# Start-up reordering: the query projection runs ahead of the first value tiles, with split Wq loads and a new order of the early weight and context groups

A Trainium2 kernel in raw Bass, reviewed for correctness before it was run.

## The reference

~~~python
import numpy as np
import jax
import jax.numpy as jnp
def _softmax(x, axis=-1):
    return jax.nn.softmax(x, axis=axis)
def _gelu(x):
    return jax.nn.gelu(x, approximate=True)
def _silu(x):
    return jax.nn.silu(x)
def _sigmoid(x):
    return jax.nn.sigmoid(x)
def _layernorm(x, axis=-1, eps=1e-05):
    m = jnp.mean(x, axis=axis, keepdims=True)
    v = jnp.var(x, axis=axis, keepdims=True)
    return (x - m) / jnp.sqrt(v + eps)
def _scatter_add(tgt, idx, src, axis=0):
    return tgt.at[idx].add(src)
def _segment_sum(src, seg, n):
    return jax.ops.segment_sum(src, seg, n)
kernel_name = 'mk_perceiver_d1_seqx_r2_c2c347'
def setup_inputs(seed: int=0):
    np.random.seed(seed)
    _w = jnp.asarray
    def _rec_inputs():
        import jax
        import jax.numpy as jnp
        _rk = jax.random.key(seed)
        x = 7.22e-05 + 1 * jax.random.normal(jax.random.fold_in(_rk, 1), (8, 128, 512), jnp.float32)
        _lenS = 128 - jax.random.randint(jax.random.fold_in(_rk, 7), (8,), 0, max(1, 128 // 4) + 1, jnp.int32)
        _lenS2 = 2048 - jax.random.randint(jax.random.fold_in(_rk, 8), (8,), 0, max(1, 2048 // 4) + 1, jnp.int32)
        _ctx_768P = jax.random.normal(jax.random.fold_in(_rk, 11), (8, 16, 384), jnp.float32)
        _ctx_768c = jax.random.dirichlet(jax.random.fold_in(_rk, 511), 0.3 * jnp.ones((16,), jnp.float32), (8, 2048))
        _ctx_768t = jnp.einsum('bsk,bkd->bsd', _ctx_768c, _ctx_768P)
        _ctx_768t = _ctx_768t * jax.lax.rsqrt(jnp.mean(jnp.square(_ctx_768t)) + 1e-12) * 0.953939
        ctx_768 = -0.000191848 + 0.999787 * (_ctx_768t + 0.3 * jax.random.normal(jax.random.fold_in(_rk, 611), (8, 2048, 384), jnp.float32))
        return (x, ctx_768)
    x, ctx_768 = _rec_inputs()
    def _L0_xattn_setup():
        import jax, jax.numpy as jnp
        import numpy as np
        HEADS = 8
        DIM_HEAD = 64
        SCALE = DIM_HEAD ** (-0.5)
        key = jax.random.key(seed)
        ks = jax.random.split(key, 7)
        B, Nq, Nc = (4, 1024, 1024)
        Dq, Dc = (512, 384)
        inner = HEADS * DIM_HEAD
        x = jax.random.normal(ks[0], (B, Nq, Dq), dtype=jnp.float32)
        context = jax.random.normal(ks[1], (B, Nc, Dc), dtype=jnp.float32)
        Wq = jax.random.normal(ks[2], (Dq, inner), dtype=jnp.float32) * Dq ** (-0.5)
        Wk = jax.random.normal(ks[3], (Dc, inner), dtype=jnp.float32) * Dc ** (-0.5)
        Wv = jax.random.normal(ks[4], (Dc, inner), dtype=jnp.float32) * Dc ** (-0.5)
        Wo = jax.random.normal(ks[5], (inner, Dq), dtype=jnp.float32) * inner ** (-0.5)
        bo = jax.random.normal(ks[6], (Dq,), dtype=jnp.float32) * 0.01
        return {'x': x, 'context': context, 'Wq': Wq, 'Wk': Wk, 'Wv': Wv, 'Wo': Wo, 'bo': bo}
    _L0_xattn_all = _L0_xattn_setup()
    _L0_xattn_in = {k: v for k, v in _L0_xattn_all.items() if k in ('Wq', 'Wk', 'Wv', 'Wo', 'bo')}
    del _L0_xattn_all
    def _L0_attn_setup():
        import jax, jax.numpy as jnp
        import numpy as np
        B, T, D = (8, 1024, 512)
        K_SIZE = 512
        key = jax.random.key(seed)
        ks = jax.random.split(key, 4)
        s = 0.02
        return {'minibatch': jax.random.normal(ks[0], (B, T, D), dtype=jnp.float32), 'Wq': jax.random.normal(ks[1], (D, K_SIZE), dtype=jnp.float32) * s, 'bq': jnp.zeros((K_SIZE,), dtype=jnp.float32), 'Wk': jax.random.normal(ks[2], (D, K_SIZE), dtype=jnp.float32) * s, 'bk': jnp.zeros((K_SIZE,), dtype=jnp.float32), 'Wv': jax.random.normal(ks[3], (D, D), dtype=jnp.float32) * s, 'bv': jnp.zeros((D,), dtype=jnp.float32)}
    _L0_attn_all = _L0_attn_setup()
    _L0_attn_in = {k: v for k, v in _L0_attn_all.items() if k in ('Wq', 'bq', 'Wk', 'bk', 'Wv', 'bv')}
    del _L0_attn_all
    def _L0_ffn_setup():
        import jax, jax.numpy as jnp
        import numpy as np
        EXP_W, MAN_W = (4, 3)
        EXP_MAC, MAN_MAC = (5, 10)
        B, S, D = (8, 1024, 512)
        H = 4 * D
        def float_quantize(x, exp, man):
            bias = 2 ** (exp - 1) - 1
            min_exp = 1 - bias
            max_val = (2.0 - 2.0 ** (-man)) * 2.0 ** bias
            ax = jnp.abs(x)
            e = jnp.floor(jnp.log2(jnp.where(ax > 0, ax, 1.0)))
            e = jnp.maximum(e, float(min_exp))
            scale = jnp.exp2(e - man)
            q = jnp.round(x / scale) * scale
            q = jnp.where(jnp.abs(q) > max_val, jnp.sign(x) * jnp.inf, q)
            return jnp.where(ax == 0, x, q)
        key = jax.random.key(seed)
        k = jax.random.split(key, 5)
        return {'x': jax.random.normal(k[0], (B, S, D), dtype=jnp.float32), 'w1': jax.random.normal(k[1], (H, D), dtype=jnp.float32) * 0.02, 'b1': jax.random.normal(k[2], (H,), dtype=jnp.float32) * 0.02, 'w2': jax.random.normal(k[3], (D, H), dtype=jnp.float32) * 0.02, 'b2': jax.random.normal(k[4], (D,), dtype=jnp.float32) * 0.02}
    _L0_ffn_all = _L0_ffn_setup()
    _L0_ffn_in = {k: v for k, v in _L0_ffn_all.items() if k in ('w1', 'b1', 'w2', 'b2')}
    del _L0_ffn_all
    return {'x': x, 'ctx_768': ctx_768, 'L0_xattn_Wq': _L0_xattn_in['Wq'], 'L0_xattn_Wk': _L0_xattn_in['Wk'], 'L0_xattn_Wv': _L0_xattn_in['Wv'], 'L0_xattn_Wo': _L0_xattn_in['Wo'], 'L0_xattn_bo': _L0_xattn_in['bo'], 'L0_attn_Wq': _L0_attn_in['Wq'], 'L0_attn_bq': _L0_attn_in['bq'], 'L0_attn_Wk': _L0_attn_in['Wk'], 'L0_attn_bk': _L0_attn_in['bk'], 'L0_attn_Wv': _L0_attn_in['Wv'], 'L0_attn_bv': _L0_attn_in['bv'], 'L0_ffn_w1': _L0_ffn_in['w1'], 'L0_ffn_b1': _L0_ffn_in['b1'], 'L0_ffn_w2': _L0_ffn_in['w2'], 'L0_ffn_b2': _L0_ffn_in['b2']}
def reference(x, ctx_768, L0_xattn_Wq, L0_xattn_Wk, L0_xattn_Wv, L0_xattn_Wo, L0_xattn_bo, L0_attn_Wq, L0_attn_bq, L0_attn_Wk, L0_attn_bk, L0_attn_Wv, L0_attn_bv, L0_ffn_w1, L0_ffn_b1, L0_ffn_w2, L0_ffn_b2):
    import jax
    import jax.numpy as jnp
    def _L0_xattn_ref(x, context, Wq, Wk, Wv, Wo, bo):
        import jax, jax.numpy as jnp
        import numpy as np
        HEADS = 8
        DIM_HEAD = 64
        SCALE = DIM_HEAD ** (-0.5)
        B, Nq, _ = x.shape
        q = (x @ Wq).reshape(B, Nq, HEADS, DIM_HEAD)
        k = (context @ Wk).reshape(B, context.shape[1], HEADS, DIM_HEAD)
        v = (context @ Wv).reshape(B, context.shape[1], HEADS, DIM_HEAD)
        sim = jnp.einsum('bihd,bjhd->bhij', q, k) * SCALE
        attn = jax.nn.softmax(sim, axis=-1)
        out = jnp.einsum('bhij,bjhd->bihd', attn, v)
        out = out.reshape(B, Nq, HEADS * DIM_HEAD)
        return out @ Wo + bo
    def _L0_attn_ref(minibatch, Wq, bq, Wk, bk, Wv, bv):
        import jax, jax.numpy as jnp
        import numpy as np
        B, T, D = (8, 1024, 512)
        K_SIZE = 512
        queries = minibatch @ Wq + bq
        keys = minibatch @ Wk + bk
        values = minibatch @ Wv + bv
        logits = jnp.einsum('bik,bjk->bij', queries, keys)
        t = logits.shape[1]
        causal = jnp.triu(jnp.ones((t, t), dtype=bool), k=1)
        logits = jnp.where(causal[None, :, :], -jnp.inf, logits)
        sqrt_k = jnp.sqrt(jnp.asarray(Wq.shape[1], dtype=logits.dtype))
        probs = jax.nn.softmax(logits, axis=1) / sqrt_k
        read = jnp.einsum('bij,bjv->biv', probs, values)
        return minibatch + read
    def _L0_ffn_ref(x, w1, b1, w2, b2):
        import jax, jax.numpy as jnp
        import numpy as np
        EXP_W, MAN_W = (4, 3)
        EXP_MAC, MAN_MAC = (5, 10)
        B, S, D = (8, 1024, 512)
        H = 4 * D
        def float_quantize(x, exp, man):
            bias = 2 ** (exp - 1) - 1
            min_exp = 1 - bias
            max_val = (2.0 - 2.0 ** (-man)) * 2.0 ** bias
            ax = jnp.abs(x)
            e = jnp.floor(jnp.log2(jnp.where(ax > 0, ax, 1.0)))
            e = jnp.maximum(e, float(min_exp))
            scale = jnp.exp2(e - man)
            q = jnp.round(x / scale) * scale
            q = jnp.where(jnp.abs(q) > max_val, jnp.sign(x) * jnp.inf, q)
            return jnp.where(ax == 0, x, q)
        h = jax.nn.relu(jnp.einsum('bsd,hd->bsh', x, w1) + b1)
        hq = float_quantize(h, EXP_W, MAN_W)
        wq = float_quantize(w2, EXP_W, MAN_W)
        bq = float_quantize(b2, EXP_MAC, MAN_MAC)
        out = jnp.einsum('bsh,dh->bsd', hq, wq) + bq
        out = float_quantize(out, EXP_MAC, MAN_MAC)
        return out
    x = x + _L0_xattn_ref(_layernorm(x, axis=-1), ctx_768, L0_xattn_Wq, L0_xattn_Wk, L0_xattn_Wv, L0_xattn_Wo, L0_xattn_bo)
    x = x + _L0_attn_ref(_layernorm(x, axis=-1), L0_attn_Wq, L0_attn_bq, L0_attn_Wk, L0_attn_bk, L0_attn_Wv, L0_attn_bv)
    x = x + _L0_ffn_ref(_layernorm(x, axis=-1), L0_ffn_w1, L0_ffn_b1, L0_ffn_w2, L0_ffn_b2)
    return x
_drawn_inputs = setup_inputs
def setup_inputs(seed=0):
    import zlib
    import numpy as np
    out = dict(_drawn_inputs(seed))
    spreads = {'L0_attn_bq': (0.0, 0.8), 'L0_attn_bk': (0.0, 0.8), 'L0_attn_bv': (0.0, 0.8)}
    factors = {'L0_xattn_bo': 6.099,
     'L0_attn_Wq': 5.632,
     'L0_attn_Wk': 6.059,
     'L0_attn_Wv': 5.144,
     'L0_ffn_b1': 8.0,
     'L0_ffn_b2': 6.262}
    for name, (base, spread) in spreads.items():
        noise = np.random.default_rng([zlib.crc32(name.encode()), seed]).standard_normal(out[name].shape)
        drawn = base * np.exp(spread * noise) if base else spread * noise
        out[name] = jnp.asarray(drawn.astype(out[name].dtype))
    for name, factor in factors.items():
        out[name] = (out[name] * factor).astype(out[name].dtype)
    return out
~~~

## The kernel before

This version passed the check below.

Parts that the change does not touch are left out, as marked.

~~~python
import concourse.bass as bass
from concourse import mybir
from contextlib import ExitStack
F32 = mybir.dt.float32
F32R = mybir.dt.float32r
F16 = mybir.dt.float16
BF16 = mybir.dt.bfloat16
F8 = mybir.dt.float8e4
ALU = mybir.AluOpType
ACT = mybir.ActivationFunctionType
AX = mybir.AxisListType.X
RMAX = bass.bass_isa.ReduceOp.max
P = 128
B, T, D = 8, 128, 512
S, DC = 2048, 384
HEADS, DH = 8, 64
PAIRS = HEADS // 2
QUARTERS = 4
QW = S // QUARTERS
JT = QW // P
NJ = S // P
CC = DC // P
DCH = D // P
H = 4 * D
HC = H // P
VW = 2 * DH + 2
SCALE = DH ** -0.5
SHIFT = 10.0
V_SCALE = 16.0
EPS = 1e-5
MASKED = -3.0e38
# ... lines 32 to 40 left out
def perceiver_kernel(nc, x, ctx_t, xwq, xwk, xwv, xwo, xbo, awq, abq, awk, abk, awv, abv,
# ... lines 42 to 71 left out
    selfw, end2 = place(nc, base, [
        ("wo_h", [P, DCH, D], F32R), ("wo_l", [P, DCH, D], F32R),
        ("aq_h", [P, DCH, D], F32R), ("aq_l", [P, DCH, D], F32R),
        ("ak_h", [P, DCH, D], F32R), ("ak_l", [P, DCH, D], F32R),
        ("av_h", [P, DCH, D], F32R), ("av_l", [P, DCH, D], F32R),
        ("raw2", [P, 3, D], F32),
    ])
    assert end2 <= late_base
    last, end3 = place(nc, late_base, [
        ("xr", [P, B, D], F32), ("at_h", [P, DCH, B * T], F32R), ("at_l", [P, DCH, B * T], F32R),
        ("q2", [P, DCH, B * T], F32), ("k2", [P, DCH, B * T], F32), ("v2", [P, B, D], F32),
        ("logit", [P, 2, T], F32), ("prob", [P, 2, T], F32), ("probn", [P, 2, T], F32),
        ("nmax", [P, B], F32), ("psum_row", [P, B], F32), ("prec", [P, B], F32),
    ])
    ffn, end4 = place(nc, base, [
        ("w1_h", [P, 4, DCH, P], F32R), ("w1_l", [P, 4, DCH, P], F32R), ("raw3", [P, 4, DCH, P], F32),
        ("w2_b", [P, HC, D], BF16), ("raw4", [P, 2, D], F32), ("w2_8", [P, 2, D], F8),
        ("h_8", [P, 2, D], F8), ("y16", [P, 2, D], F16),
# ... lines 90 to 93 left out
    g = {**keep, **early, **va, **first, **cross, **selfw, **last, **ffn}
    (q_then_o, ident, causal, bo_row, bv_row, b2_row, bq_col, bk_col, b1_col, b2_half, stats, mean_var, rstd, exponent, token) = keep.values()
    (ctx_h, ctx_l, raw, wk_h, wk_l, wv_h, wv_l) = early.values()
    v = g["v"]
    (x_in, xt_h, xt_l, wq_raw, wq_h, wq_l) = first.values()
    st = [g["st0"], g["st1"]]
    p_h, p_l, k_h, k_l, qd_h, qd_l = (g[n] for n in ("p_h", "p_l", "k_h", "k_l", "qd_h", "qd_l"))
# ... lines 101 to 106 left out
    (w1_h, w1_l, raw3, w2_b, raw4, w2_8, h_8, y16) = ffn.values()
    def f32(ap):
        return ap.bitcast(F32)
    with ExitStack() as ctx:
        def psum(name, shape):
            return ctx.enter_context(nc.psum_tensor(name, shape, F32))
        def sem(name):
            return ctx.enter_context(nc.semaphore(name))
        kv_ps = [psum(f"kv_ps{i}", [P, 512]) for i in range(2)]
        s_ps = [psum(f"s_ps{i}", [P, 1024]) for i in range(2)]
        o_ps = [psum(f"o_ps{i}", [P, 512]) for i in range(2)]
        t_bank = [s_ps[i // 2][:, 512 * (i % 2):512 * (i % 2) + 512] for i in range(4)]
        const_ready = sem("const_ready")
        small_landed = sem("small_landed")
        x_landed = [sem(f"x_landed{r}") for r in range(B)]
        wq_landed = sem("wq_landed")
        wq_hi = sem("wq_hi")
        wq_ready = sem("wq_ready")
        norm_step = sem("norm_step")
        rstd_ready = sem("rstd_ready")
        eps_added = sem("eps_added")
        var_ready = sem("var_ready")
        xn_ready = sem("xn_ready")
        xt_filled = sem("xt_filled")
        xt_hi = sem("xt_hi")
        xt_ready = sem("xt_ready")
        q_filled = sem("q_filled")
        q_copied = sem("q_copied")
        raw_landed = [sem(f"raw_landed{c}") for c in range(CC)]
        raw_scaled = sem("raw_scaled")
        raw_hi = sem("raw_hi")
        raw_split = sem("raw_split")
        kv_filled = sem("kv_filled")
        kv_hi = sem("kv_hi")
        kv_split = sem("kv_split")
        v_ones = sem("v_ones")
        qd_zero = sem("qd_zero")
# ... lines 144 to 197 left out
        y_ready = sem("y_ready")
        out_stored = sem("out_stored")
        block = ctx.enter_context(nc.Block())
        def nq(b, p, q):
            return 16 * b + 4 * p + q
        def opening(b, p):
            return isinstance(b, int) and b == 0 and p == 0
        def v_at(b, p, q):
            return q if opening(b, p) else 2 * nq(b, p, q)
        def k_at(b, p, q):
            return QUARTERS + q if opening(b, p) else 2 * nq(b, p, q) + 1
        def v_bank(b, p, q):
            return kv_ps[q % 2 if opening(b, p) else 0]
        def k_bank(b, p, q):
            return kv_ps[q % 2 if opening(b, p) else 1]
        WV_GROUP, WK_GROUP = 0, 3
        def ctx_group(b, q):
            return (1, 2, 4, 5)[q] if isinstance(b, int) and b == 0 else 4 * b + 2 + q
        def before(b, p, back=1):
            return (b, p - back) if p >= back else (b - 1, p - back + PAIRS)
        def v_rows_of(p, q):
            j = 8 * (p % 2) + 2 * q
            return slice(j, j + 2), slice(4 * (p // 2), 4 * (p // 2) + 4)
        @block.sync
        def _(sp):
            def load_raw(c, src, g_at):
                if not (isinstance(g_at, int) and g_at == 0):
                    sp.wait_ge(raw_split, 3 * g_at + c - 2)
                sp.dma_start(raw[:, c, :], src).then_inc(raw_landed[c], 16)
            for c in range(CC):
                load_raw(c, xwv[c * P:(c + 1) * P, :], WV_GROUP)
            for q in range(QUARTERS):
                if ctx_group(0, q) == WK_GROUP + 1:
                    for c in range(CC):
                        load_raw(c, xwk[c * P:(c + 1) * P, :], WK_GROUP)
                for c in range(CC):
                    load_raw(c, ctx_t[0, q, c], ctx_group(0, q))
            with sp.Fori(1, B) as b:
                for q in range(QUARTERS):
                    for c in range(CC):
                        load_raw(c, ctx_t[b, q, c], ctx_group(b, q))
            sp.wait_ge(kv_filled, k_at(B - 1, 3, 3) + 1)
            for i in range(16):
                if i >= 3:
                    sp.wait_ge(raw2_split, i - 2)
                sp.dma_start(raw2[:, i % 3, :], w_dram[i // 4][(i % 4) * P:(i % 4 + 1) * P, :])\
                    .then_inc(raw2_landed[i % 3], 16)
                if i == 3:
                    sp.wait_ge(o_ready, B * PAIRS)
                    for r in range(B):
                        sp.dma_start(xr[:, r, :], x[r]).then_inc(xr_landed[r], 16)
            sp.wait_ge(mm2_filled, 24)
            for i in range(HC):
                if i >= 4:
                    sp.wait_ge(w1_split, i - 3)
                sp.dma_start(raw3[:, i % 4, :, :], w1_t[i]).then_inc(raw3_landed[i % 4], 16)
                if i >= 2:
                    sp.wait_ge(w2_q8, i - 1)
                sp.dma_start(raw4[:, i % 2, :], w2_t[i * P:(i + 1) * P, :]).then_inc(raw4_landed[i % 2], 16)
            for r in range(B):
                sp.wait_ge(y_ready, r + 1)
                sp.dma_start(out[r], xr[:, r, :]).then_inc(out_stored, 16)
            sp.wait_ge(out_stored, 16 * B)
        @block.tensor
        def _(pe):
            def three_passes(acc, lefts, rights, n):
                (lh, ll), (rh, rl) = lefts, rights
                todo = [(lh, rh, c) for c in range(n)] + [(ll, rh, c) for c in range(n)] + [(lh, rl, c) for c in range(n)]
                for i, (a, m, c) in enumerate(todo):
                    mm = pe.matmul(acc, a(c), m(c), start=(i == 0), stop=(i == len(todo) - 1))
                return mm
            def k_quarter(b, p, q):
                if opening(b, p):
                    pe.wait_ge(raw_split, 3 * max(ctx_group(b, q), WK_GROUP) + 3)
                elif p == 0 and q:
                    pe.wait_ge(raw_split, 3 * ctx_group(b, q) + 3)
                if not (opening(b, p) and q < 2):
                    pe.wait_ge(kv_split, k_at(b, p, q) - 1)
                cols = slice(p * P, p * P + P)
                three_passes(k_bank(b, p, q)[:, :],
                             (lambda c: wk_h[:, c, cols], lambda c: wk_l[:, c, cols]),
                             (lambda c: ctx_h[:, q, c, :], lambda c: ctx_l[:, q, c, :]), CC).then_inc(kv_filled, 1)
            def v_tiles(b, p, q):
                if p == 0 and q % 2 == 0 and (opening(b, p) or q == 0):
                    pe.wait_ge(raw_split, 3 * ctx_group(b, q // 2) + 3)
                if not (opening(b, p) and q < 2):
                    pe.wait_ge(kv_split, v_at(b, p, q) - 1)
                tiles, heads = v_rows_of(p, q)
                cols = slice(heads.start * DH, heads.stop * DH)
                for j in (tiles.start, tiles.start + 1):
                    rows = slice(j % JT * P, j % JT * P + P)
                    half = (j - tiles.start) * 256
                    mm = three_passes(v_bank(b, p, q)[:, half:half + 256],
# ... lines 291 to 293 left out
            def s_quarter(b, p, q):
                n = nq(b, p, q)
                pe.wait_ge(kv_split, k_at(b, p, q) + 1)
                if q == 0:
                    pe.wait_ge(qd_ready, 4 * b + p + 1)
                if not (isinstance(n, int) and n < 2):
                    pe.wait_ge(s_staged, n - 1)
                for j in range(JT):
                    rows = slice(j * P, j * P + P)
                    mm = three_passes(s_ps[q % 2][:, j * 256:j * 256 + 256],
                                      (lambda c: k_h[:, q % 2, rows], lambda c: k_l[:, q % 2, rows]),
                                      (lambda c: qd_h[:, p, :], lambda c: qd_l[:, p, :]), 1)
                mm.then_inc(s_filled, 1)
            def pv_quarter(b, p, q):
                pe.wait_ge(p_ready, nq(b, p, q) + 1)
                for h in range(2):
                    for j in range(q * JT, q * JT + JT):
                        acc, rows = o_ps[p % 2], slice(h * T, h * T + T)
                        pe.matmul(acc[:, h * VW:h * VW + VW], p_h[:, j, rows], v[:, j, 2 * p + h, :],
                                  start=(j == 0 and h == 0), stop=False, skip_group_check=True)
                        mm = pe.matmul(acc[:, h * VW:h * VW + DH + 1], p_l[:, j, rows], v[:, j, 2 * p + h, 0:DH + 1],
                                       start=False, stop=(j == NJ - 1), skip_group_check=True)
                mm.then_inc(pv_done, 1)
            for q in range(QUARTERS):
                v_tiles(0, 0, q)
            pe.wait_ge(const_ready, 5)
            for r in range(B):
                pe.wait_ge(xn_ready, r + 1)
                if r >= 4:
                    pe.wait_ge(xt_ready, r - 3)
                for c in range(DCH):
                    mm = pe.transpose(t_bank[r % 4][:, c * P:c * P + P], x_in[:, r, c * P:c * P + P], ident[:, :])
                mm.then_inc(xt_filled, 1)
            pe.wait_ge(wq_ready, DCH)
            for i in range(8):
                half, p = i // 4, i % 4
                pe.wait_ge(xt_ready, 4 * half + 4)
                if i >= 2:
                    pe.wait_ge(q_copied, i - 1)
                else:
                    pe.wait_ge(kv_split, QUARTERS)
                three_passes(kv_ps[i % 2][:, :],
                             (lambda c: wq_h[:, c, p * P:p * P + P], lambda c: wq_l[:, c, p * P:p * P + P]),
                             (lambda c: xt_h[:, c, half * 512:half * 512 + 512],
                              lambda c: xt_l[:, c, half * 512:half * 512 + 512]), DCH).then_inc(q_filled, 1)
            pe.wait_ge(q_copied, 8)
            def stage(b, p):
                prev, prev2 = before(b, p), before(b, p, 2)
                begun = not (isinstance(b, int) and b == 0)
                for q in range(QUARTERS):
                    if not opening(b, p):
                        v_tiles(b, p, q)
                    k_quarter(b, p, q)
                    if q:
                        s_quarter(b, p, q - 1)
                    elif begun or p >= 1:
                        s_quarter(*prev, 3)
                    if q < 3 and (begun or p >= 2):
                        pv_quarter(*prev2, q + 1)
                    if q == 3 and (begun or p >= 1):
                        pv_quarter(*prev, 0)
            stage(0, 0)
# ... lines 356 to 364 left out
            for q in (1, 2, 3):
                pv_quarter(B - 1, 2, q)
            for q in range(QUARTERS):
                pv_quarter(B - 1, 3, q)
            def transposes(i, src):
                if i >= 2:
                    pe.wait_ge(tr_split, i - 1)
                for c in range(DCH):
                    mm = pe.transpose(kv_ps[i % 2][:, c * P:c * P + P], src[:, i % B, c * P:c * P + P], ident[:, :])
                mm.then_inc(tr_filled, 1)
# ... lines 375 to 378 left out
            for r in range(B):
                pe.wait_ge(tr_split, r + 1)
                if r >= 2:
                    pe.wait_ge(x1_ready, r - 1)
                rows = slice(r * P, r * P + P)
                three_passes(o_ps[r % 2][:, :], (lambda c: at_h[:, c, rows], lambda c: at_l[:, c, rows]),
                             (lambda c: w_h[0][:, c, :], lambda c: w_l[0][:, c, :]), DCH).then_inc(acc_filled, 1)
                if r >= 2:
                    pe.wait_ge(xn2_ready, r - 1)
# ... lines 388 to 411 left out
            def logits(b):
# ... lines 413 to 417 left out
                rows = slice(b * P, b * P + P)
                for c in range(DCH):
                    mm = pe.matmul(kv_ps[0][:, 0:T], k2[:, c, rows], q2[:, c, rows], start=(c == 0), stop=(c == DCH - 1))
                mm.then_inc(logit_filled, 1)
            def read(b):
                pe.wait_ge(probn_ready, b + 1)
                pe.wait_ge(mm2_copied_v, b + 1)
                if b >= 2:
                    pe.wait_ge(x2_ready, b - 1)
                else:
                    pe.wait_ge(x1_ready, B)
                pe.matmul(o_ps[b % 2][:, :], probn[:, b % 2, :], v2[:, b, :], start=True, stop=True).then_inc(read_filled, 1)
# ... lines 430 to 445 left out
            for i in range(HC):
                pe.wait_ge(w1_split, i + 1)
                for half in range(2):
# ... lines 449 to 451 left out
                    if m >= 4:
                        pe.wait_ge(h_q8, m - 3)
                    rows = slice(half * 512, half * 512 + 512)
                    three_passes(t_bank[m % 4], (lambda c: w1_h[:, i % 4, c, :], lambda c: w1_l[:, i % 4, c, :]),
                                 (lambda c: at_h[:, c, rows], lambda c: at_l[:, c, rows]), DCH).then_inc(h_filled, 1)
            pe.wait_ge(h_ready, 2 * HC)
            pe.wait_ge(w2_ready, HC)
            for r in range(B):
                if r >= 2:
                    pe.wait_ge(y_q16, r - 1)
                for i in range(HC):
                    mm = pe.matmul(o_ps[r % 2][:, :], hq[:, i, r * P:r * P + P], w2_b[:, i, :],
                                   start=(i == 0), stop=(i == HC - 1))
                mm.then_inc(y_filled, 1)
        @block.scalar
        def _(act):
            for r in range(B):
                act.dma_start(x_in[:, r, :], x[r]).then_inc(x_landed[r], 16)
            act.dma_start(wq_raw[:, :, :], xwq.rearrange("(c p) n -> p c n", p=P)).then_inc(wq_landed, 16)
            for row, src in ((bo_row, xbo), (bv_row, abv), (b2_row, b2)):
                act.dma_start(row[:, :], src.rearrange("(a n) -> a n", a=1).broadcast_to([P, D]))\
                    .then_inc(small_landed, 16)
            for col, src in ((bq_col, abq), (bk_col, abk), (b1_col, b1)):
                act.dma_start(col[:, :], src).then_inc(small_landed, 16)
            def k_high(b, p, q):
                act.wait_ge(kv_filled, k_at(b, p, q) + 1)
                act.activation(k_h[:, q % 2, :], k_bank(b, p, q)[:, :], ACT.Copy).then_inc(kv_hi, 1)
            def v_high(b, p, q):
                act.wait_ge(kv_filled, v_at(b, p, q) + 1)
                tiles, heads = v_rows_of(p, q)
                act.activation(v[:, tiles, heads, 0:DH],
                               v_bank(b, p, q)[:, :].rearrange("p (j h d) -> p j h d", j=2, d=DH), ACT.Copy).then_inc(kv_hi, 1)
            def stage_scores(b, p, q):
                act.wait_ge(s_filled, nq(b, p, q) + 1)
# ... lines 486 to 491 left out
            def weights_high(b, p, q):
                act.wait_ge(exp_done, nq(b, p, q) + 1)
                if not (isinstance(b, int) and b == 0 and p == 0):
                    act.wait_ge(pv_done, nq(b, p, q) - 3)
                act.activation(p_h[:, JT * q:JT * q + JT, :], st[p % 2][:, JT * q:JT * q + JT, :], ACT.Copy)\
                    .then_inc(ph_act, 1)
            def q_high(b, p):
                if not (isinstance(b, int) and b == 0):
                    act.wait_ge(s_filled, nq(b, p, 3) - 15)
                for h in range(2):
                    rows = slice(h * DH, h * DH + DH)
                    ins = act.activation(qd_h[rows, p, h * T:h * T + T], q_then_o[rows, b, p * P:p * P + P], ACT.Copy)
                ins.then_inc(qd_hi, 1)
            def o_copy(b, p):
                act.wait_ge(pv_done, nq(b, p, 3) + 1)
                act.activation(o_raw[:, p % 2, :, :], o_ps[p % 2][:, 0:2 * VW].rearrange("p (h d) -> p h d", h=2),
                               ACT.Copy).then_inc(o_copied, 1)
            for q in range(QUARTERS):
                v_high(0, 0, q)
            for r in range(B):
                act.wait_ge(xt_filled, r + 1)
                act.activation(xt_h[:, :, r * P:r * P + P], t_bank[r % 4].rearrange("p (c n) -> p c n", c=DCH),
                               ACT.Copy).then_inc(xt_hi, 1)
            for i in range(8):
                half, p = i // 4, i % 4
                act.wait_ge(q_filled, i + 1)
                act.activation(q_then_o[:, 4 * half:4 * half + 4, p * P:p * P + P],
                               kv_ps[i % 2][:, :].rearrange("p (b n) -> p b n", b=4), ACT.Copy).then_inc(q_copied, 1)
            act.wait_ge(qd_zero, 2)
            act.wait_ge(q_copied, 8)
            for p in range(PAIRS):
                q_high(0, p)
            def stage(b, p):
                prev, prev2 = before(b, p), before(b, p, 2)
                begun = not (isinstance(b, int) and b == 0)
                last_batch = isinstance(b, int) and b == B - 1
                for q in range(QUARTERS):
                    if not opening(b, p):
                        v_high(b, p, q)
                    if q == 2 and (begun or p >= 1):
                        exps(*prev, 0)
                        exps(*prev, 1)
                        weights_high(*prev, 0)
                    if q == 3 and (begun or p >= 1):
# ... lines 536 to 562 left out
            o_copy(B - 1, 2)
            for q in range(QUARTERS):
                exps(B - 1, 3, q)
                if q < 2:
# ... lines 567 to 610 left out
        def _(dve):
            def raw_high(dst, c, g_at, scale=None):
# ... lines 613 to 617 left out
                dve.tensor_copy(dst, src).then_inc(raw_hi, 1)
            def ctx_high(b, q):
                if not (isinstance(b, int) and b == 0):
                    dve.wait_ge(kv_filled, k_at(b, 3, q) - 31)
                for c in range(CC):
                    raw_high(ctx_h[:, q, c, :], c, ctx_group(b, q))
            def k_low(b, p, q):
                dve.wait_ge(kv_hi, k_at(b, p, q) + 1)
                dve.tensor_tensor(k_l[:, q % 2, :], k_bank(b, p, q)[:, :], f32(k_h[:, q % 2, :]), ALU.subtract)\
                    .then_inc(kv_split, 1)
            def v_low(b, p, q):
                dve.wait_ge(kv_hi, v_at(b, p, q) + 1)
                tiles, heads = v_rows_of(p, q)
                dve.tensor_tensor(v[:, tiles, heads, DH + 1:2 * DH + 1],
                                  v_bank(b, p, q)[:, :].rearrange("p (j h d) -> p j h d", j=2, d=DH),
                                  v[:, tiles, heads, 0:DH], ALU.subtract).then_inc(kv_split, 1)
            def half_maximum(b, p, half):
                dve.wait_ge(s_staged, nq(b, p, 2 * half + 1) + 1)
# ... lines 636 to 638 left out
            def maximum(b, p):
                half_maximum(b, p, 1)
                dve.wait_ge(half_done, 2 * (4 * b + p) + 2)
                dve.tensor_tensor(part_max[:, p % 2, :], half_max[:, 0, :], half_max[:, 1, :], ALU.max)\
                    .then_inc(part_done, 1)
            def subtract(b, p, q):
                if q == 0:
                    dve.wait_ge(max_done, 4 * b + p + 1)
                t = st[p % 2][:, JT * q:JT * q + JT, :]
                m = row_max[:, p % 2, :].rearrange("p (a i) -> p a i", a=1).broadcast_to([P, JT, 2 * T])
                dve.tensor_tensor(t, t, m, ALU.subtract).then_inc(sub_done, 1)
            def weights_high(b, p, q):
                dve.wait_ge(exp_done, nq(b, p, q) + 1)
                if not (isinstance(b, int) and b == 0 and p == 0):
                    dve.wait_ge(pv_done, nq(b, p, q) - 3)
                dve.tensor_copy(p_h[:, JT * q:JT * q + JT, :], st[p % 2][:, JT * q:JT * q + JT, :]).then_inc(ph_dve, 1)
            def q_low(b, p):
                dve.wait_ge(qd_hi, 4 * b + p + 1)
                for h in range(2):
                    rows = slice(h * DH, h * DH + DH)
                    ins = dve.tensor_tensor(qd_l[rows, p, h * T:h * T + T], q_then_o[rows, b, p * P:p * P + P],
                                            f32(qd_h[rows, p, h * T:h * T + T]), ALU.subtract)
                ins.then_inc(qd_ready, 1)
            def o_norm(b, p):
# ... lines 663 to 669 left out
                    ins = dve.tensor_scalar(q_then_o[:, b, p * P + h * DH:p * P + h * DH + DH], o[:, h, 0:DH],
                                            o[:, h, VW - 1:VW], 1.0 / V_SCALE, ALU.mult, ALU.mult)
                ins.then_inc(o_ready, 1)
            def row_stats(rows):
                for r in rows:
                    dve.wait_ge(x_landed[r], 16)
                    dve.bn_stats(stats[:, r, :], x_in[:, r, :]).then_inc(norm_step, 1)
                dve.wait_ge(norm_step, 2 * rows[0] + 4)
                for r in rows:
                    dve.bn_aggr(mean_var[:, r, :], stats[:, r, :]).then_inc(norm_step, 1)
            def row_norm(rows):
                dve.wait_ge(rstd_ready, rows[0] // 4 + 1)
                for r in rows:
                    dve.tensor_scalar(x_in[:, r, :], x_in[:, r, :], mean_var[:, r, 0:1], rstd[:, r:r + 1],
                                      ALU.subtract, ALU.mult).then_inc(xn_ready, 1)
            def turned_low_x(r):
                dve.wait_ge(xt_hi, r + 1)
                rows = slice(r * P, r * P + P)
                dve.tensor_tensor(xt_l[:, :, rows], t_bank[r % 4].rearrange("p (c n) -> p c n", c=DCH),
                                  f32(xt_h[:, :, rows]), ALU.subtract).then_inc(xt_ready, 1)
            for c in range(CC):
                raw_high(wv_h[:, c, :], c, WV_GROUP, V_SCALE)
            ctx_high(0, 0)
            row_stats(range(4))
            ctx_high(0, 1)
            for q in (0, 1):
                v_low(0, 0, q)
            row_norm(range(4))
            row_stats(range(4, B))
            for q in (2, 3):
                v_low(0, 0, q)
            row_norm(range(4, B))
            dve.wait_ge(wq_landed, 16)
            dve.tensor_copy(wq_h[:, :, :], wq_raw[:, :, :]).then_inc(wq_hi, 1)
            for r in range(4):
                turned_low_x(r)
            for c in range(CC):
                raw_high(wk_h[:, c, :], c, WK_GROUP)
            for r in range(4, B):
                turned_low_x(r)
            ctx_high(0, 2)
            ctx_high(0, 3)
            dve.wait_ge(qd_zero, 2)
            for p in range(PAIRS):
                q_low(0, p)
            def w_high(i):
                dve.wait_ge(raw2_landed[i % 3], 16 * (i // 3) + 16)
                dve.tensor_copy(w_h[i // 4][:, i % 4, :], raw2[:, i % 3, :]).then_inc(raw2_hi, 1)
            def stage(b, p):
                prev, prev2 = before(b, p), before(b, p, 2)
                begun = not (isinstance(b, int) and b == 0)
                last_batch = isinstance(b, int) and b == B - 1
                for q in range(QUARTERS):
                    if q == 1 and (begun or p >= 1):
                        maximum(*prev)
                    if q == 2 and (begun or p >= 1):
                        subtract(*prev, 0)
                        subtract(*prev, 1)
                    if not opening(b, p):
                        v_low(b, p, q)
                    if q == 2 and (begun or p >= 1):
                        subtract(*prev, 2)
                        subtract(*prev, 3)
                    if q == 3 and (begun or p >= 1):
                        weights_high(*prev, 2)
                    k_low(b, p, q)
                    if p == 3 and q and not last_batch:
                        ctx_high(b + 1, q - 1)
                    if p == 0 and q == 1 and begun:
                        ctx_high(b, 3)
                    if q == 3 and (begun or p >= 1):
                        weights_high(*prev, 3)
# ... lines 742 to 760 left out
            maximum(B - 1, 3)
            for q in range(QUARTERS):
                subtract(B - 1, 3, q)
            o_norm(B - 1, 2)
# ... lines 765 to 769 left out
            def turned_low(i):
                dve.wait_ge(tr_hi, i + 1)
                rows = slice(i % B * P, i % B * P + P)
                dve.tensor_tensor(at_l[:, :, rows], kv_ps[i % 2][:, :].rearrange("p (c n) -> p c n", c=DCH),
                                  f32(at_h[:, :, rows]), ALU.subtract).then_inc(tr_split, 1)
            def norm(i, ready, n):
                r = i % B
                dve.wait_ge(ready, n)
                dve.bn_stats(stats[:, r, :], xr[:, r, :]).then_inc(ln_step, 1)
                dve.wait_ge(ln_step, i + 1)
                dve.bn_aggr(mean_var[:, r, :], stats[:, r, :]).then_inc(var_ready, 1)
                dve.wait_ge(rstd_ready, i + 3)
                dve.tensor_scalar(q_then_o[:, r, :], xr[:, r, :], mean_var[:, r, 0:1], rstd[:, r:r + 1],
                                  ALU.subtract, ALU.mult).then_inc(xn2_ready, 1)
            for i in range(B):
                turned_low(i)
# ... lines 786 to 868 left out
        def _(pool):
            pool.memset(ident[:, :], 0.0).then_inc(const_ready, 1)
            pool.memset(causal[:, :], 0.0).then_inc(const_ready, 1)
            pool.memset(exponent[:, :], -0.5).then_inc(const_ready, 1)
            pool.wait_ge(const_ready, 3)
            pool.affine_select(out=ident[:, :], in_=ident[:, :], compare_op=ALU.not_equal, fill=1.0,
                               base=0, pattern=[[-1, P]], channel_multiplier=1).then_inc(const_ready, 1)
            pool.affine_select(out=causal[:, :], in_=causal[:, :], compare_op=ALU.is_ge, fill=MASKED,
                               base=0, pattern=[[1, P]], channel_multiplier=-1).then_inc(const_ready, 1)
            pool.memset(v[:, :, :, DH:DH + 1], 1.0).then_inc(v_ones, 1)
            pool.memset(v[:, :, :, VW - 1:VW], 0.0).then_inc(v_ones, 1)
            def inverse_root(var, root, power, i):
                pool.tensor_scalar(root, var, EPS, None, ALU.add).then_inc(eps_added, 1)
                pool.wait_ge(eps_added, i + 1)
                pool.tensor_tensor(root, root, power, ALU.pow).then_inc(rstd_ready, 1)
            def raw_low(hi, lo, c, i):
                pool.wait_ge(raw_hi, i + 1)
                pool.tensor_tensor(lo, raw[:, c, :], f32(hi), ALU.subtract).then_inc(raw_split, 1)
            def ctx_low(b, q):
                for c in range(CC):
                    raw_low(ctx_h[:, q, c, :], ctx_l[:, q, c, :], c, 3 * ctx_group(b, q) + c)
            def all_max(b, p):
                pool.wait_ge(part_done, 4 * b + p + 1)
                pool.tensor_tensor(token[:, :], exponent[:, 0:1], exponent[:, 0:1], ALU.add)
                pool.partition_all_reduce(row_max[:, p % 2, :], part_max[:, p % 2, :], P, RMAX).then_inc(max_done, 1)
            def weights_low(b, p, q):
                if q < 2:
                    pool.wait_ge(ph_act, 2 * (4 * b + p) + q + 1)
                else:
                    pool.wait_ge(ph_dve, 2 * (4 * b + p) + q - 1)
                t = slice(JT * q, JT * q + JT)
                pool.tensor_tensor(p_l[:, t, :], st[p % 2][:, t, :], p_h[:, t, :], ALU.subtract).then_inc(p_ready, 1)
            for c in range(CC):
                raw_low(wv_h[:, c, :], wv_l[:, c, :], c, 3 * WV_GROUP + c)
            ctx_low(0, 0)
            for half in range(2):
                rows = slice(4 * half, 4 * half + 4)
                if half:
                    pool.wait_ge(norm_step, 16)
                else:
                    pool.wait_ge(norm_step, 8)
                inverse_root(mean_var[:, rows, 1], rstd[:, rows], exponent[:, rows], half)
                if half == 0:
                    ctx_low(0, 1)
            pool.wait_ge(wq_hi, 1)
            for c in range(DCH):
                pool.tensor_tensor(wq_l[:, c, :], wq_raw[:, c, :], f32(wq_h[:, c, :]), ALU.subtract).then_inc(wq_ready, 1)
            for c in range(CC):
                raw_low(wk_h[:, c, :], wk_l[:, c, :], c, 3 * WK_GROUP + c)
            ctx_low(0, 2)
            ctx_low(0, 3)
            pool.wait_ge(q_filled, 8)
            pool.memset(f32(qd_h[:, :, :]), 0.0).then_inc(qd_zero, 1)
            pool.memset(f32(qd_l[:, :, :]), 0.0).then_inc(qd_zero, 1)
            def stage(b, p):
                prev = before(b, p)
                begun = not (isinstance(b, int) and b == 0)
                last_batch = isinstance(b, int) and b == B - 1
                if begun or p >= 1:
                    all_max(*prev)
                if p == 0 and begun:
                    ctx_low(b, 3)
                if p == 3 and not last_batch:
                    ctx_low(b + 1, 0)
                for q in range(QUARTERS):
                    if begun or p >= 1:
                        weights_low(*prev, q)
                    if p == 3 and q in (0, 2) and not last_batch:
                        ctx_low(b + 1, 1 + q // 2)
            stage(0, 0)
            stage(0, 1)
# ... lines 940 to 946 left out
            all_max(B - 1, 3)
            for q in range(QUARTERS):
                weights_low(B - 1, 3, q)
            def w_low(i):
                pool.wait_ge(raw2_hi, i + 1)
                pool.tensor_tensor(w_l[i // 4][:, i % 4, :], raw2[:, i % 3, :], f32(w_h[i // 4][:, i % 4, :]),
                                   ALU.subtract).then_inc(raw2_split, 1)
            for i in range(4):
                w_low(i)
# ... lines 956 to 959 left out
            def inverse_deviation(i):
                r = i % B
                pool.wait_ge(var_ready, i + 1)
                inverse_root(mean_var[:, r, 1:2], rstd[:, r:r + 1], exponent[:, 0:1], i + 2)
            for r in range(B):
                inverse_deviation(r)
# ... lines 966 to 972 left out
            for i in range(HC):
                pool.wait_ge(w1_hi, i + 1)
                pool.tensor_tensor(w1_l[:, i % 4, :, :], raw3[:, i % 4, :, :], f32(w1_h[:, i % 4, :, :]),
                                   ALU.subtract).then_inc(w1_split, 1)
            for r in range(B):
                pool.wait_ge(y_q16, r + 1)
                pool.tensor_tensor(xr[:, r, :], xr[:, r, :], y16[:, r % 2, :], ALU.add).then_inc(y_ready, 1)
def kernel(**inputs):
# ... lines 981 to 998 left out
    for name, t in arrays.items():
        feed[f"in_{name}"] = np.ascontiguousarray(t)
        args.append(nc.dram_tensor(f"in_{name}", t.shape, mybir.dt.from_np(t.dtype), kind="ExternalInput").ap())
    args.append(nc.dram_tensor("out_0", (B, T, D), F32, kind="ExternalOutput").ap())
# ... lines 1003 to 1006 left out
~~~

## The change

The start of the kernel is rearranged so that the layernorm of x, its transposes and the query projection come first, and the first batch's value tiles follow. Wq is loaded in four chunks on the sync queue, each with its own semaphore, so that its high/low split can begin as soon as a chunk lands. The raw staging order becomes Wv, context quarter 0, Wk, then context quarters 1 to 3. Query tiles are interleaved with the second half of the transposes to keep the tensor engine busy while the Vector engine and GpSimd prepare the remaining operands.

~~~diff
--- before.py
+++ after.py
@@ -118,9 +118,9 @@
         t_bank = [s_ps[i // 2][:, 512 * (i % 2):512 * (i % 2) + 512] for i in range(4)]
         const_ready = sem("const_ready")
         small_landed = sem("small_landed")
         x_landed = [sem(f"x_landed{r}") for r in range(B)]
-        wq_landed = sem("wq_landed")
+        wq_landed = [sem(f"wq_landed{c}") for c in range(DCH)]
         wq_hi = sem("wq_hi")
         wq_ready = sem("wq_ready")
         norm_step = sem("norm_step")
         rstd_ready = sem("rstd_ready")
@@ -209,11 +209,11 @@
         def v_bank(b, p, q):
             return kv_ps[q % 2 if opening(b, p) else 0]
         def k_bank(b, p, q):
             return kv_ps[q % 2 if opening(b, p) else 1]
-        WV_GROUP, WK_GROUP = 0, 3
+        WV_GROUP, WK_GROUP = 0, 2
         def ctx_group(b, q):
-            return (1, 2, 4, 5)[q] if isinstance(b, int) and b == 0 else 4 * b + 2 + q
+            return (1, 3, 4, 5)[q] if isinstance(b, int) and b == 0 else 4 * b + 2 + q
         def before(b, p, back=1):
             return (b, p - back) if p >= back else (b - 1, p - back + PAIRS)
         def v_rows_of(p, q):
             j = 8 * (p % 2) + 2 * q
@@ -223,8 +223,10 @@
             def load_raw(c, src, g_at):
                 if not (isinstance(g_at, int) and g_at == 0):
                     sp.wait_ge(raw_split, 3 * g_at + c - 2)
                 sp.dma_start(raw[:, c, :], src).then_inc(raw_landed[c], 16)
+            for c in range(DCH):
+                sp.dma_start(wq_raw[:, c, :], xwq[c * P:(c + 1) * P, :]).then_inc(wq_landed[c], 16)
             for c in range(CC):
                 load_raw(c, xwv[c * P:(c + 1) * P, :], WV_GROUP)
             for q in range(QUARTERS):
                 if ctx_group(0, q) == WK_GROUP + 1:
@@ -313,31 +315,38 @@
                                   start=(j == 0 and h == 0), stop=False, skip_group_check=True)
                         mm = pe.matmul(acc[:, h * VW:h * VW + DH + 1], p_l[:, j, rows], v[:, j, 2 * p + h, 0:DH + 1],
                                        start=False, stop=(j == NJ - 1), skip_group_check=True)
                 mm.then_inc(pv_done, 1)
-            for q in range(QUARTERS):
-                v_tiles(0, 0, q)
-            pe.wait_ge(const_ready, 5)
-            for r in range(B):
+            def turn_x(r):
                 pe.wait_ge(xn_ready, r + 1)
                 if r >= 4:
                     pe.wait_ge(xt_ready, r - 3)
                 for c in range(DCH):
                     mm = pe.transpose(t_bank[r % 4][:, c * P:c * P + P], x_in[:, r, c * P:c * P + P], ident[:, :])
                 mm.then_inc(xt_filled, 1)
-            pe.wait_ge(wq_ready, DCH)
-            for i in range(8):
+            def q_tile(i):
                 half, p = i // 4, i % 4
-                pe.wait_ge(xt_ready, 4 * half + 4)
+                if p == 0:
+                    pe.wait_ge(xt_ready, 4 * half + 4)
                 if i >= 2:
                     pe.wait_ge(q_copied, i - 1)
-                else:
-                    pe.wait_ge(kv_split, QUARTERS)
                 three_passes(kv_ps[i % 2][:, :],
                              (lambda c: wq_h[:, c, p * P:p * P + P], lambda c: wq_l[:, c, p * P:p * P + P]),
                              (lambda c: xt_h[:, c, half * 512:half * 512 + 512],
                               lambda c: xt_l[:, c, half * 512:half * 512 + 512]), DCH).then_inc(q_filled, 1)
+            pe.wait_ge(const_ready, 5)
+            for r in range(4):
+                turn_x(r)
+            pe.wait_ge(wq_ready, DCH)
+            for i in range(3):
+                q_tile(i)
+            for r in range(4, B):
+                turn_x(r)
+            for i in range(3, 8):
+                q_tile(i)
             pe.wait_ge(q_copied, 8)
+            for q in range(QUARTERS):
+                v_tiles(0, 0, q)
             def stage(b, p):
                 prev, prev2 = before(b, p), before(b, p, 2)
                 begun = not (isinstance(b, int) and b == 0)
                 for q in range(QUARTERS):
@@ -466,9 +475,8 @@
         @block.scalar
         def _(act):
             for r in range(B):
                 act.dma_start(x_in[:, r, :], x[r]).then_inc(x_landed[r], 16)
-            act.dma_start(wq_raw[:, :, :], xwq.rearrange("(c p) n -> p c n", p=P)).then_inc(wq_landed, 16)
             for row, src in ((bo_row, xbo), (bv_row, abv), (b2_row, b2)):
                 act.dma_start(row[:, :], src.rearrange("(a n) -> a n", a=1).broadcast_to([P, D]))\
                     .then_inc(small_landed, 16)
             for col, src in ((bq_col, abq), (bk_col, abk), (b1_col, b1)):
@@ -505,19 +513,27 @@
             def o_copy(b, p):
                 act.wait_ge(pv_done, nq(b, p, 3) + 1)
                 act.activation(o_raw[:, p % 2, :, :], o_ps[p % 2][:, 0:2 * VW].rearrange("p (h d) -> p h d", h=2),
                                ACT.Copy).then_inc(o_copied, 1)
-            for q in range(QUARTERS):
-                v_high(0, 0, q)
-            for r in range(B):
+            def turned_high_x(r):
                 act.wait_ge(xt_filled, r + 1)
                 act.activation(xt_h[:, :, r * P:r * P + P], t_bank[r % 4].rearrange("p (c n) -> p c n", c=DCH),
                                ACT.Copy).then_inc(xt_hi, 1)
-            for i in range(8):
+            def q_copy(i):
                 half, p = i // 4, i % 4
                 act.wait_ge(q_filled, i + 1)
                 act.activation(q_then_o[:, 4 * half:4 * half + 4, p * P:p * P + P],
                                kv_ps[i % 2][:, :].rearrange("p (b n) -> p b n", b=4), ACT.Copy).then_inc(q_copied, 1)
+            for r in range(4):
+                turned_high_x(r)
+            for i in range(3):
+                q_copy(i)
+            for r in range(4, B):
+                turned_high_x(r)
+            for i in range(3, 8):
+                q_copy(i)
+            for q in range(QUARTERS):
+                v_high(0, 0, q)
             act.wait_ge(qd_zero, 2)
             act.wait_ge(q_copied, 8)
             for p in range(PAIRS):
                 q_high(0, p)
@@ -681,35 +697,37 @@
                 dve.wait_ge(rstd_ready, rows[0] // 4 + 1)
                 for r in rows:
                     dve.tensor_scalar(x_in[:, r, :], x_in[:, r, :], mean_var[:, r, 0:1], rstd[:, r:r + 1],
                                       ALU.subtract, ALU.mult).then_inc(xn_ready, 1)
+            def wq_high(c):
+                dve.wait_ge(wq_landed[c], 16)
+                dve.tensor_copy(wq_h[:, c, :], wq_raw[:, c, :]).then_inc(wq_hi, 1)
             def turned_low_x(r):
                 dve.wait_ge(xt_hi, r + 1)
                 rows = slice(r * P, r * P + P)
                 dve.tensor_tensor(xt_l[:, :, rows], t_bank[r % 4].rearrange("p (c n) -> p c n", c=DCH),
                                   f32(xt_h[:, :, rows]), ALU.subtract).then_inc(xt_ready, 1)
+            row_stats(range(4))
+            for c in range(2):
+                wq_high(c)
+            row_norm(range(4))
+            for c in range(2, DCH):
+                wq_high(c)
+            for r in range(4):
+                turned_low_x(r)
+            row_stats(range(4, B))
+            row_norm(range(4, B))
             for c in range(CC):
                 raw_high(wv_h[:, c, :], c, WV_GROUP, V_SCALE)
+            for r in range(4, B):
+                turned_low_x(r)
             ctx_high(0, 0)
-            row_stats(range(4))
-            ctx_high(0, 1)
-            for q in (0, 1):
-                v_low(0, 0, q)
-            row_norm(range(4))
-            row_stats(range(4, B))
-            for q in (2, 3):
-                v_low(0, 0, q)
-            row_norm(range(4, B))
-            dve.wait_ge(wq_landed, 16)
-            dve.tensor_copy(wq_h[:, :, :], wq_raw[:, :, :]).then_inc(wq_hi, 1)
-            for r in range(4):
-                turned_low_x(r)
             for c in range(CC):
                 raw_high(wk_h[:, c, :], c, WK_GROUP)
-            for r in range(4, B):
-                turned_low_x(r)
-            ctx_high(0, 2)
-            ctx_high(0, 3)
+            for q in range(1, QUARTERS):
+                ctx_high(0, q)
+            for q in range(QUARTERS):
+                v_low(0, 0, q)
             dve.wait_ge(qd_zero, 2)
             for p in range(PAIRS):
                 q_low(0, p)
             def w_high(i):
@@ -897,27 +915,26 @@
                 else:
                     pool.wait_ge(ph_dve, 2 * (4 * b + p) + q - 1)
                 t = slice(JT * q, JT * q + JT)
                 pool.tensor_tensor(p_l[:, t, :], st[p % 2][:, t, :], p_h[:, t, :], ALU.subtract).then_inc(p_ready, 1)
+            def wq_low(c):
+                pool.wait_ge(wq_hi, c + 1)
+                pool.tensor_tensor(wq_l[:, c, :], wq_raw[:, c, :], f32(wq_h[:, c, :]), ALU.subtract).then_inc(wq_ready, 1)
+            def x_inverse_deviation(half):
+                rows = slice(4 * half, 4 * half + 4)
+                pool.wait_ge(norm_step, 8 * half + 8)
+                inverse_root(mean_var[:, rows, 1], rstd[:, rows], exponent[:, rows], half)
+            x_inverse_deviation(0)
+            for c in range(DCH):
+                wq_low(c)
+            x_inverse_deviation(1)
             for c in range(CC):
                 raw_low(wv_h[:, c, :], wv_l[:, c, :], c, 3 * WV_GROUP + c)
             ctx_low(0, 0)
-            for half in range(2):
-                rows = slice(4 * half, 4 * half + 4)
-                if half:
-                    pool.wait_ge(norm_step, 16)
-                else:
-                    pool.wait_ge(norm_step, 8)
-                inverse_root(mean_var[:, rows, 1], rstd[:, rows], exponent[:, rows], half)
-                if half == 0:
-                    ctx_low(0, 1)
-            pool.wait_ge(wq_hi, 1)
-            for c in range(DCH):
-                pool.tensor_tensor(wq_l[:, c, :], wq_raw[:, c, :], f32(wq_h[:, c, :]), ALU.subtract).then_inc(wq_ready, 1)
             for c in range(CC):
                 raw_low(wk_h[:, c, :], wk_l[:, c, :], c, 3 * WK_GROUP + c)
-            ctx_low(0, 2)
-            ctx_low(0, 3)
+            for q in range(1, QUARTERS):
+                ctx_low(0, q)
             pool.wait_ge(q_filled, 8)
             pool.memset(f32(qd_h[:, :, :]), 0.0).then_inc(qd_zero, 1)
             pool.memset(f32(qd_l[:, :, :]), 0.0).then_inc(qd_zero, 1)
             def stage(b, p):
~~~

## The check

The check is the build for the chip, then a run in the instruction-level simulator with its race detector on. The run must end, and the outputs must be finite and agree with the reference within bounds. The ways it can end:

A. it passes
B. a data race: two accesses to the same memory (SBUF, PSUM or DRAM) that nothing orders, a PSUM bank conflict among them
C. a semaphore race: a wait that different increments can meet, or an increment or clear that is not ordered with a wait and can change what the wait sees
D. deadlock or hang: instructions wait on each other for ever, whether the build finds the cycle, the simulator stops, or the run times out
E. NaN or inf turns up in an output or on the way
F. wrong values: finite, but they differ from the reference by more than the check allows
G. a read of memory that was never written or still holds another tile's data, or an access out of bounds
H. the build refuses the kernel: no space, an operand or instruction that the hardware rules do not allow, or a check of the builder such as low-precision accumulation
I. the chip stops the program with an error

## The review, before the run

The riskiest area is `kv_ps`. Its two banks are shared by the query tiles, the opening V tiles and the opening K quarters, and the change alters the order of these users.

**kv_ps, query to V.** `q_tile(0)` and `q_tile(1)` are now the first users, so they need no wait. Later query tiles wait for `q_copied` at `i - 1`. `pe.wait_ge(q_copied, 8)` precedes `v_tiles(0, 0, 0)`. Safe.

**kv_ps, V to V.** `v_tiles(0,0,2)` waits for `kv_split` ≥ 1 and `v_tiles(0,0,3)` for `kv_split` ≥ 2. These cover the evacuation of V quarters 0 and 1. Safe.

**kv_ps, V to K.** This is the least trustworthy place.
- In the opening, `v_bank` and `k_bank` both return `kv_ps[q % 2]`. V quarter 2 therefore sits in `kv_ps[0]` and V quarter 3 in `kv_ps[1]`.
- The next PE work is `k_quarter(0,0,0)` into `kv_ps[0]`, then `k_quarter(0,0,1)` into `kv_ps[1]`.
- `k_quarter` guards its bank with `if not (opening(b, p) and q < 2): pe.wait_ge(kv_split, k_at(b, p, q) - 1)`, which skips exactly these two quarters. The skipped waits would have been `kv_split` ≥ 3 and ≥ 4.
- The old order made the skip legal. `q_tile` 0 and 1 waited for `kv_split` ≥ `QUARTERS`, and `q_copied` 8 came after that. The change deletes this wait and puts V after `q_copied`.
- The only waits left before the two K quarters are `raw_split` ≥ 9 and ≥ 12. GpSimd's `raw_low` raises those, and they do not depend on `v_low`.
- The strongest `kv_split` value PE has seen is 2. The first stronger wait is `s_quarter(0,0,0)` at 5, after both K quarters have been issued.

So PE's write of `kv_ps[0]` is unordered with ACT's `v_high(0,0,2)` and DVE's `v_low(0,0,2)`. The same holds for `kv_ps[1]` and quarter 3. Simulated timing may let the reads finish first, because V quarter 3 takes 18 matmuls, but no semaphore says so. On the chip, an overlap on one bank and quadrant is the collision described on the Trainium skill's page "PSUM — Partial Sum Buffer".

**Raw staging.** Groups are Wv 0, ctx0 1, Wk 2, ctx1 3, ctx2 4, ctx3 5. SP's load order, DVE's `raw_high` order and GpSimd's `raw_low` indices all agree. `3 * g_at + c - 2` frees each slot correctly. Wk is loaded before ctx1, since `ctx_group(0, 1)` is 3. For b ≥ 1 the groups continue at 6.

**Wq.** There are four semaphores for four DMAs, each waited at 16. `wq_hi` reaches 4 and `wq_low(c)` waits for c+1. PE waits for `wq_ready` ≥ 4, which also covers DVE's writes of `wq_h`.

**Normalisation.** `norm_step` reaches 4, 8, 12, 16. DVE waits for 4 and 12, GpSimd for 8 and 16. `rstd_ready` is 1 then 2, matching `rows[0] // 4 + 1`.

**Transposes.** `t_bank[r % 4]` is reused after `xt_ready` ≥ r−3. `q_tile(0)` waits for 4 and `q_tile(4)` for 8. The wait of 8 also clears `s_ps` for the scores.

**Deadlock.** ACT and PE agree on the order: four transposes, three query tiles, four transposes, five query tiles, then V; DVE, which has no query-tile work, takes the transposes and V in the same order. GpSimd's second `x_inverse_deviation` needs only `norm_step` 16, which DVE reaches without the Wv split. DVE finishes all context splits before `v_low`, and none of them waits on V. No cycle found.

**Buffers placed over one another.** The `qd` memsets still wait for `q_filled` 8. The K and score writes follow the query matmuls through `kv_filled` and `s_filled`.

**Numerics, shapes, build.** The arithmetic and the tiles are unchanged. Three more semaphores are unlikely to exceed the limit.

Chances: A 7%, B 84%, C 1%, D 3%, E 1%, F 2%, G 1%, H 1%, I 0%.

Forecast: B.

## The result

The version failed with a data race.

~~~text
PsumBankConflict: PSUM bank conflict (core 0): Activation READ(kv_ps0) and the earlier PE WRITE(kv_ps0) both use PSUM bank 0, partitions 0-31, and nothing orders them: the earlier instruction is PE instruction #201 and engine Activation is only synchronized with PE instructions through #182. Two engines may not access one 2048-byte PSUM bank within the same 32-partition quadrant at the same time, reads included and whether or not their bytes overlap (here partitions 0-127 on PE and 0-127 on Activation): the bank is one single-ported RAM per partition and the hardware does not arbitrate. On trn2 the NEFF runs to completion and NRT reports TRAINIUM_NC_ERROR_TYPE_PSUM_COLLISION (NRT_EXEC_COMPLETED_WITH_ERR, code 1004), a colliding read can return corrupted data and a colliding Activation or DVE write is mostly dropped; measured for every pairing of a PE write, an Activation read or write and a DVE read or write in one block, clean across quadrants and across banks. Order the two with a semaphore wait, or put them on different banks. (neuron-cc's scheduler fences such pairs, in a pass concourse does not run; Tile serializes the accesses to each PSUM bank.)
Prior Instruction I-618 :  PE Matmult wait:S[raw_split]>=9 out=[dt.float32@kv_ps0_set:[[512, 128], [1, 512]]] in=[dt.float32r@ctx_h_64_set:[[6144, 128], [1, 512]], dt.float32r@wk_h_67_set:[[1536, 128], [1, 128]]] start_tensor_calc=True stop_tensor_calc=False tile_size=(128, 128) tile_position=(0, 0) 
Current Instruction I-3966 : ACT Activation wait:S[kv_filled]>=3 out=[dt.float16@v_71_set+4160:[[16640, 128], [1040, 2], [130, 4], [1, 64]]] in=[dt.float32@kv_ps0_set:[[512, 128], [1, 512]], 0, 1, 0] func=ActivationFunctionType.Copy  update:S[kv_hi]++1
~~~

## The repair

A later version passed the same check. Against the failing version:

~~~diff
--- before.py
+++ after.py
@@ -267,20 +267,19 @@
                 todo = [(lh, rh, c) for c in range(n)] + [(ll, rh, c) for c in range(n)] + [(lh, rl, c) for c in range(n)]
                 for i, (a, m, c) in enumerate(todo):
                     mm = pe.matmul(acc, a(c), m(c), start=(i == 0), stop=(i == len(todo) - 1))
                 return mm
             def k_quarter(b, p, q):
                 if opening(b, p):
                     pe.wait_ge(raw_split, 3 * max(ctx_group(b, q), WK_GROUP) + 3)
                 elif p == 0 and q:
                     pe.wait_ge(raw_split, 3 * ctx_group(b, q) + 3)
-                if not (opening(b, p) and q < 2):
-                    pe.wait_ge(kv_split, k_at(b, p, q) - 1)
+                pe.wait_ge(kv_split, k_at(b, p, q) - 1)
                 cols = slice(p * P, p * P + P)
                 three_passes(k_bank(b, p, q)[:, :],
                              (lambda c: wk_h[:, c, cols], lambda c: wk_l[:, c, cols]),
                              (lambda c: ctx_h[:, q, c, :], lambda c: ctx_l[:, q, c, :]), CC).then_inc(kv_filled, 1)
             def v_tiles(b, p, q):
                 if p == 0 and q % 2 == 0 and (opening(b, p) or q == 0):
                     pe.wait_ge(raw_split, 3 * ctx_group(b, q // 2) + 3)
                 if not (opening(b, p) and q < 2):
                     pe.wait_ge(kv_split, v_at(b, p, q) - 1)
~~~

## Why

**The lines that cause it.** In the opening, `v_bank` and `k_bank` both return `kv_ps[q % 2]`. Value quarter 2 and K quarter 0 therefore share `kv_ps[0]`, and value quarter 3 and K quarter 1 share `kv_ps[1]`. `k_quarter` guards its bank with `if not (opening(b, p) and q < 2):` before `pe.wait_ge(kv_split, k_at(b, p, q) - 1)`. For opening quarters 0 and 1 the wait is skipped.

In the earlier version the skip was harmless. PE issued the value tiles first, and the first two query tiles then waited with `pe.wait_ge(kv_split, QUARTERS)`. By the time PE reached the K quarters it had seen `kv_split` ≥ 4.

The change moved the value tiles behind `pe.wait_ge(q_copied, 8)` and deleted the wait for `kv_split` ≥ `QUARTERS`. `k_quarter` itself was not edited. Its exemption rested on an order that no longer existed.

**How the message comes about.** The prior instruction carries `wait:S[raw_split]>=9`. That is `3 * max(ctx_group(0, 0), WK_GROUP) + 3` with values 1 and 2. It reads `wk_h` and `ctx_h`, writes `kv_ps0` and has `start_tensor_calc=True`, so it is the first matmul of `k_quarter(0, 0, 0)`.

The current instruction waits `S[kv_filled]>=3`, which is `v_at(0, 0, 2) + 1`. It writes `v` at offset 4160, which is tile 4 at 1040 per tile. It is `v_high(0, 0, 2)`.

The PE numbers fit as well, counting matmuls and transposes and taking nine matmuls per value tile:
- Four transposed rows give 16 instructions, three query tiles 36, four more rows 16 and five query tiles 60, in all 128.
- Each value quarter adds 18, so quarter 2 ends at 182 and quarter 3 at 200.
- PE #201 is then the first K matmul.

`kv_filled` ≥ 3 orders ACT only after #182, as the tool says. In the other direction, the strongest `kv_split` value PE has waited for is 2, from `v_tiles(0, 0, 3)`. That covers the evacuation of value quarters 0 and 1 only. Nothing orders #201 with ACT's read of value quarter 2.

**The repair.** It removes the exemption, so every `k_quarter` waits for `kv_split` ≥ `k_at(b, p, q) - 1`.
- For K quarter 0 this is 3, so `v_low(0, 0, 2)` is done. That instruction had waited for `kv_hi` ≥ 3, so ACT's read is done too.
- For K quarter 1 it is 4, which covers value quarter 3 in the same way.

This orders both readers of both banks before PE's new writes, so it is a cure and not a silencing. No new cycle arises, since neither `v_high` nor `v_low` of the opening waits on a K quarter, and the later version passed. All other stages, and K quarters 2 and 3 of the opening, already had the wait. The repair shown touches nothing else, so the Wq split, the new group numbers and the interleaving stand as the change made them.

**Not settled.** The run stopped at one pair. The `kv_ps[1]` pair and DVE's reads in `v_low` follow from the code but were not reported. The message calls the PE write earlier, but it does not show whether value data was actually overwritten in simulated time.

## On a chip

Yes, it can do harm: nothing in the program keeps PE's K matmul from writing the bank before or while ACT or DVE still reads the value tiles. An overlap raises the collision error and mostly gives wrong data to the colliding reader, as the tool message and the Trainium skill's page "PSUM — Partial Sum Buffer" state; a K write finished before the read would replace the value product, which follows from the code. Whether a given run hits either depends on timing, and no chip run is shown.

## The review in hindsight

The review was right in letter, bank and instruction pair. The deciding step was to follow the unedited `k_quarter` after the edited code and ask what had made its skipped wait legal: "The change deletes this wait and puts V after `q_copied`." It then added up what PE had really waited for, "The strongest `kv_split` value PE has seen is 2", against the 3 and 4 that the skipped waits would have required. It also checked that `raw_split` ≥ 9 and ≥ 12 could not stand in for them, and 9 is the very wait the tool printed on the prior instruction.

Its remark that "Simulated timing may let the reads finish first" was only a possibility. The message names the PE write as the earlier access, without showing what the read returned. This did not affect the forecast, because the review rested on the missing order and not on timing.

## What to carry to other kernels

When phases that share a PSUM bank are reordered, look for conditional waits in code that the change does not touch: a skipped wait is a claim about what ran before. For each phase's first use of a bank after the move, write down the highest semaphore value the writing engine has already waited for and compare it with the count at which the last reader is done. A wait on the producer's fill count orders the reader after the fill, but it does not keep the next writer away until the read is over.
